# A change to a kernel

A Trainium2 kernel in raw Bass. Each change is traced through the code before it is run; then its result is given, and at the end why.

## The inputs

From the reference program:

~~~python
kernel_name = 'mk_decoder_preln_d1_seqx_r8_85ac7c'
~~~

The reference program's inputs, by name, type and shape:

~~~text
x: float32 [4, 256, 128]
ctx_1024: float32 [4, 1601, 128]
mask_Bx1xSxS2_ff0: float32 [4, 1, 256, 1601]
L0_attn_w_qkv: float32 [3072, 128]
L0_attn_w_proj: float32 [128, 1024]
L0_attn_b_proj: float32 [128]
L0_xattn_wo_w: float32 [128, 128]
L0_xattn_wo_b: float32 [128]
L0_ffn_Wgate: float32 [128, 8]
L0_ffn_bgate: float32 [8]
L0_ffn_W1: float32 [8, 128, 256]
L0_ffn_b1: float32 [8, 256]
L0_ffn_W2: float32 [8, 128, 256]
L0_ffn_b2: float32 [8, 256]
L0_ffn_Wg: float32 [8, 256, 256]
L0_ffn_bg: float32 [8, 256]
L0_ffn_Wl: float32 [8, 256, 256]
L0_ffn_bl: float32 [8, 256]
L0_ffn_W3: float32 [8, 256, 128]
L0_ffn_b3: float32 [8, 128]
~~~

## The kernel

This version passes the check below. Parts that the changes do not touch are left out, as marked.

~~~python
import concourse.bass as bass
from concourse import mybir
from contextlib import ExitStack
F32 = mybir.dt.float32
BF16 = mybir.dt.bfloat16
I16 = mybir.dt.int16
U32 = mybir.dt.uint32
ALU = mybir.AluOpType
ACT = mybir.ActivationFunctionType
AX = mybir.AxisListType
RMAX = bass.bass_isa.ReduceOp.max
B, S, D = 4, 256, 128
T = B * S
NT = T // 128
S2 = 1601
KT = (S2 + 127) // 128
KFULL = S2 // 128
KTAIL = S2 - KFULL * 128
H, DH = 16, 64
HP = H // 2
XD = D // H
HG = H // 4
NE, FF = 8, 256
NG = 2 * HG
FXP = 4096.0
NUDGE = 1.0 + 2.0 ** -22
# ... lines 27 to 33 stand in the diff
SHIFT = KROWS
SROWS = KROWS + 3
BURST = 12
GROUPS = B * HG
STEPS = KT * GROUPS
PAIRS = STEPS
CHUNK = 512
REST = S2 - 3 * CHUNK
# ... lines 42 to 51 left out
def maxima_after(p):
    s, late = divmod(p - (KT - 1) - SETTLED, KT)
# ... lines 54 to 60 left out
def slot_table():
# ... lines 62 to 75 left out
    return {key: n for n, key in enumerate(order)}
# ... lines 77 to 79 left out
class Chain:
    def __init__(self, eng, sem):
        self.eng, self.sem, self.base, self.n = eng, sem, 0, 0
    def step(self, ins):
        self.n += 1
        ins.then_inc(self.sem, 1)
        self.eng.wait_ge(self.sem, self.base + self.n)
# ... lines 87 to 93 left out
    def after(self, start, repetitions, steps):
        assert self.n == steps, (self.n, steps)
# ... lines 96 to 105 left out
def repeat(eng, count, body):
    body(0)
    with eng.Fori(1, count - 1) as i:
        body(i)
    body(count - 1)
def decoder_layer(nc, x, ctx_in, mask, w_qkv, w_proj, b_proj, wo_w, wo_b, Wgate, bgate,
                  W1, b1, W2, b2, Wg, bg, Wl, bl, W3, b3, out):
    stack = ExitStack()
    with stack:
# ... lines 115 to 120 left out
        x1 = sb("x1", [128, NT, D])
        acc = x_in
# ... lines 123 to 143 left out
        o16 = sb("o16", [128, S], I16)
# ... lines 145 to 149 left out
        mask_hi = sb("mask_hi", [128, 8])
        mask_any = sb("mask_any", [128, 1])
# ... lines 152 to 165 left out
        qstack_01 = sb("qstack_01", [128, 2, HP, S], BF16)
        mask_sb = sb("mask_sb", [128, 2, S2])
# ... lines 168 to 171 left out
        wpT = sb("wpT", [128, HP, D])
        region_k = sb("region_k", [128, 8 * S2])
        kstack = region_k[:, :].bitcast(BF16).rearrange("p (u h k) -> p u h k", u=2, h=HP)
        ctxT = region_k[:, 0:4 * S2].rearrange("p (u k) -> p u k", u=4)
        kparts = region_k[:, 4 * S2:7 * S2].bitcast(BF16).rearrange("p (u i k) -> p u i k", u=2, i=3)
        region_p = sb("region_p", [128, 8 * S2])
        at = 0
        def cut(region, size):
            nonlocal at
            at += size
            return region[:, at - size:at]
        qf = cut(region_p, T)
        kf = cut(region_p, T)
        vf = cut(region_p, T).rearrange("p (t e) -> p t e", t=NT)
        qkv16 = cut(region_p, 3 * T // 2).bitcast(I16).rearrange("p (c t) -> p c t", c=3)
        dot16 = cut(region_p, T).bitcast(I16).rearrange("p (u k) -> p u k", u=2)
        dotf = cut(region_p, T).bitcast(I16).rearrange("p (u k) -> p u k", u=2)
        expd = cut(region_p, 2 * T).rearrange("p (u k) -> p u k", u=2)
        attn_h = cut(region_p, 2 * T).rearrange("p (u k) -> p u k", u=2)
        attn = expd
        attnT = cut(region_p, T)
        assert at <= 8 * S2
        at = 0
        mask_odd = cut(region_p, 2 * S2).rearrange("p (u k) -> p u k", u=2)
        pT = cut(region_p, 2 * 3 * CHUNK).rearrange("p (u c) -> p u c", u=2)
        v_odd = cut(region_p, KT * (H * VW + 32 - VW)).rearrange("p (t c) -> p t c", t=KT)
        xoT = cut(region_p, HG * S).rearrange("p (g q) -> p g q", g=HG)
# ... lines 199 to 207 stand in the diff
        assert at <= 8 * S2
        at = 0
        x1s = cut(region_p, 2 * 512).rearrange("p (f t) -> p f t", f=2)
        zed = cut(region_p, 4 * 512).rearrange("p (u f t) -> p u f t", u=2, f=2)
        silu = cut(region_p, 2 * 512).rearrange("p (f t) -> p f t", f=2)
        ogl = cut(region_p, 4 * 512).rearrange("p (u f t) -> p u f t", u=2, f=2)
        region_g = sb("region_g", [128, HP * T])
        oT = region_g[:, :].rearrange("p (h t) -> p h t", h=HP)
        at = 0
        w1_sb = cut(region_g, 2 * FF).rearrange("p (u f) -> p u f", u=2)
        w2_sb = cut(region_g, 2 * FF).rearrange("p (u f) -> p u f", u=2)
        wg_sb = cut(region_g, 4 * FF).rearrange("p (u k f) -> p u k f", u=2, k=2)
        wl_sb = cut(region_g, 4 * FF).rearrange("p (u k f) -> p u k f", u=2, k=2)
        w3_sb = cut(region_g, 4 * D).rearrange("p (u k f) -> p u k f", u=2, k=2)
        qnat_123 = cut(region_g, 6 * HP * 64).bitcast(BF16).rearrange("p (t h r) -> p t h r", t=6, h=HP)
        qstack_3 = cut(region_g, HP * S // 2).bitcast(BF16).rearrange("p (h q) -> p h q", h=HP)
# ... lines 224 to 229 stand in the diff
        x_loaded = sem("x_loaded")
        small_loaded = sem("small_loaded")
        wproj_loaded = sem("wproj_loaded")
        ctx_loaded = [sem("ctx_loaded_even"), sem("ctx_loaded_odd")]
        wnat_loaded = sem("wnat_loaded")
        mask_loaded = [sem("mask_loaded_0"), sem("mask_loaded_1")]
        keys_loaded = [sem("keys_loaded_even"), sem("keys_loaded_odd")]
        ones_loaded = sem("ones_loaded")
# ... lines 238 to 259 left out
        xn_made = sem("xn_made")
# ... lines 261 to 276 left out
        o_made = sem("o_made")
        proj_mm = sem("proj_mm")
        x1_made = sem("x1_made")
        qpads_made = sem("qpads_made")
        qhigh_made = sem("qhigh_made")
# ... lines 282 to 286 left out
        probe_made = sem("probe_made")
# ... lines 288 to 291 left out
        any_made = sem("any_made")
# ... lines 293 to 324 left out
        def ctx_load(eng, b, home, signal):
            eng.dma_start(home[:, 0:KFULL, :],
                          ctx_in[b, 0:KFULL * 128, :].rearrange("(t p) d -> p t d", p=128)).then_inc(signal, 16)
            eng.dma_start(home[0:KTAIL, KFULL, :], ctx_in[b, KFULL * 128:S2, :]).then_inc(signal, 16)
# ... lines 329 to 335 left out
        def _(sp):
            sp.dma_start(x_in[:, :, :], x_tiles).then_inc(x_loaded, 16)
            sp.dma_start(wnat[:, :, :], w_rows[0:128, :, :]).then_inc(wnat_loaded, 16)
            sp.dma_start(x1[:, :, :].rearrange("p t d -> p (t d)"), w_proj).then_inc(wproj_loaded, 16)
# ... lines 340 to 344 left out
            for n, v in enumerate((b1, b2, bg, bl)):
# ... lines 346 to 354 left out
            def image_store(k):
                sp.wait_ge(kparts_made, k + 1)
                for p, (i, j) in enumerate(PRODUCTS):
                    for a in range(2):
                        sp.dma_start(kimg[CTX_ORDER[k], 64 * a + 8 * p:64 * a + 8 * p + 8, :, :].rearrange("d h k -> h d k"),
# ... lines 360 to 371 left out
            for hp in range(4, HP):
                weights_load(hp)
            def ones_load(u):
                for a in range(2):
                    sp.dma_start(kstack[64 * a + SHIFT:64 * a + SROWS, u, :, :],
                                 ones.unsqueeze(1).broadcast_to([SROWS - SHIFT, HP, S2])).then_inc(ones_loaded, 16)
# ... lines 378 to 382 left out
            def shift_load(s):
                b, g = divmod(s, HG)
# ... lines 385 to 388 left out
            for s in range(GROUPS):
                shift_load(s)
                b, g = divmod(s, HG)
# ... lines 392 to 398 left out
            sp.dma_start(out_tiles, acc[:, :, :]).then_inc(out_written, 16)
            sp.wait_ge(out_written, 16)
        @block.gpsimd
        def _(pool):
            chain = Chain(pool, pool_step)
            chain.step(pool.memset(ident[:, :], 0.0))
# ... lines 405 to 412 left out
            chain.step(pool.memset(v_aug[:, :, :], 1.0))
            def split(parts, rest, src, signal):
                for i in range(3):
                    if i < 2:
                        chain.step(pool.tensor_copy(parts[:, i, :], src))
                        chain.step(pool.tensor_tensor(rest, src, parts[:, i, :], ALU.subtract))
                        src = rest
                    else:
                        pool.tensor_copy(parts[:, i, :], src).then_inc(signal, 1)
            def move_values(nat, home, signal):
                for rows, tiles in ((128, slice(0, KFULL)), (KTAIL, slice(KFULL, KT))):
                    dst = home[0:rows, tiles, 0:H * VW].rearrange("p t (h c) -> p t h c", h=H)
                    src = nat[0:rows, tiles, :].rearrange("p t (h c) -> p t h c", h=H)
                    pool.tensor_copy(dst[:, :, :, 0:XD], src).then_inc(signal, 1)
            for k, b in enumerate(CTX_ORDER):
                pool.wait_ge(ctxT_made, 2 * k + 2)
                if k >= 2:
                    pool.wait_ge(kimg_written[k % 2], 224)
# ... lines 431 to 460 stand in the diff
                pool.wait_ge(mask_loaded[t], 16 * (b + 1))
                tile = masks[b % 2][:, t, :]
                pool.tensor_scalar(tile, tile, LOWEST, None, ALU.max).then_inc(mclamp_made, 1)
            def split_maxima(s):
                pool.wait_ge(nmax_made, s + 1)
                if s >= 2:
                    pool.wait_ge(slot_done, SLOT["maxima", s - 2] + 1)
                part = nparts[:, s % 2, :].rearrange("p (a i r) -> p a i r", a=2, i=3)
                src, rest = (home[:, s % 2, :].rearrange("p (a r) -> p a r", a=2) for home in (nmax, nrest))
                chain.step(pool.tensor_copy(part[:, :, 0, :], src))
                chain.step(pool.tensor_tensor(rest, src, part[:, :, 0, :], ALU.subtract))
                chain.step(pool.tensor_copy(part[:, :, 1, :], rest))
                chain.step(pool.tensor_tensor(rest, rest, part[:, :, 1, :], ALU.subtract))
# ... lines 474 to 480 stand in the diff
                return qn_later[:, :, :, 8 * p:8 * p + 8]
            chain.step(pool.tensor_copy(rows_of(0), xn_later))
            chain.step(pool.tensor_tensor(xn_later, xn_later, rows_of(0), ALU.subtract))
            pool.tensor_copy(rows_of(3), rows_of(0)).then_inc(qnat_made[1], 1)
            pool.tensor_copy(rows_of(5), rows_of(0)).then_inc(qnat_made[1], 1)
            chain.step(pool.tensor_copy(rows_of(1), xn_later))
            chain.step(pool.tensor_tensor(xn_later, xn_later, rows_of(1), ALU.subtract))
            pool.tensor_copy(rows_of(4), rows_of(1)).then_inc(qnat_made[1], 1)
# ... lines 489 to 495 stand in the diff
            pool.wait_ge(ctx_loaded[1], 64)
            for s in range(1, GROUPS):
                split_maxima(s)
# ... lines 499 to 505 stand in the diff
                if b + 1 < B and g == 2:
                    if b:
                        pool.wait_ge(v_loaded, 32 * b)
                        pool.wait_ge(xpv_mm, KT * HG * b)
                    move_values(v_next, v_heads[(b + 1) % 2], v_moved)
                    if b + 2 < B:
                        pool.wait_ge(v_moved, 2 * (b + 2))
                        ctx_load(pool, b + 2, v_next, v_loaded)
        @block.tensor
        def _(pe):
            pe.wait_ge(ident_made, 1)
            pe.wait_ge(wproj_loaded, 16)
            wproj_nat = x1[:, :, :].rearrange("p t d -> p (t d)")
            for n in range(HP):
                last = pe.transpose(pair[3][:, n * 128:(n + 1) * 128], wproj_nat[:, n * 128:(n + 1) * 128], ident[:, :])
            last.then_inc(wproj_T, 1)
            def ctx_transposes(k, pairs):
                pe.wait_ge(ctx_loaded[k % 2], 32 * (k // 2 + 1))
                for half, tiles in enumerate((range(0, 8), range(8, KT))):
# ... lines 525 to 527 left out
                    for t in tiles:
# ... lines 529 to 532 left out
            def xn_transposes(n, home, tiles):
                pe.wait_ge(xn_made, n)
                for i, t in enumerate(range(*tiles)):
                    last = pe.transpose(home[:, i * 128:(i + 1) * 128], xn[:, t, :], ident[:, :])
                last.then_inc(xn_T, 1)
            ctx_transposes(0, (0, 1))
            xn_transposes(1, pair[2], (0, NT))
# ... lines 540 to 572 left out
            def dots(hp, b):
# ... lines 574 to 577 left out
                for h in range(2):
                    rows = slice(64 * h, 64 * h + 64)
                    for t in range(2):
                        last = pe.matmul(pair[0][:, h * 512 + t * 256:h * 512 + (t + 1) * 256],
                                         qf[rows, b * S + t * 128:b * S + (t + 1) * 128],
                                         kf[rows, b * S:(b + 1) * S], start=True, stop=True)
# ... lines 584 to 614 left out
            def head_pair(hp):
                first, last = (isinstance(hp, int) and hp == end for end in (0, HP - 1))
                for b in range(B):
# ... lines 618 to 620 left out
                        project_v(hp + 1)
                        attn_values(hp, 1)
                    if b + 2 < B or not last:
                        dots(*batch_of(hp, b, 2))
                    if b < 2 and not last:
                        project_qk(hp + 1, b)
                    if (b or not first) and (b != 2 or last):
                        attn_values(*batch_of(hp, b, -1))
# ... lines 629 to 636 stand in the diff
                    pe.wait_ge(qpads_made, 1)
                else:
                    pe.wait_ge(qnat_made[1], 5)
                    pe.wait_ge(qpads_made, 2)
                wait(pe, qstack_made, b - 1)
                for t in range(2):
                    for h in range(HP):
                        c = h * S + t * 128
# ... lines 645 to 659 stand in the diff
                              identb[:, :].unsqueeze(1).broadcast_to([128, 4, 128]), start=True, stop=True)
            def chunks(p, masked):
                n, (s, c), home = SLOT["chunks", p], divmod(p, KT), pair[SLOT["chunks", p] % 2]
                b, g = divmod(s, HG)
                if g == 0 and c == 0:
                    pe.wait_ge(keys_loaded[b % 2], 32 * (b // 2 + 1))
                    pe.wait_ge(qstack_made, b + 1)
                    if masked:
                        pe.wait_ge(mclamp_made, 2 * b + 2)
                wait(pe, slot_done, n - 1)
                def one(a, r, at, k0, size):
                    j, q = divmod(r, 2)
                    out_ = home[:, a * 512 + at:a * 512 + at + size]
                    last = pe.matmul(out_, qstack[b][64 * a:64 * a + KROWS, 2 * g + j, q * 128:(q + 1) * 128],
                                     kstack[64 * a:64 * a + KROWS, b % 2, 2 * g + j, k0:k0 + size], start=True, stop=True)
                    if masked:
                        last = pe.matmul(out_, ident[:, :], masks[b % 2][:, q, k0:k0 + size], start=False, stop=True,
# ... lines 677 to 696 left out
            def tile_scores(e, masked):
                wait(pe, expt_made, e - 1)
                for n in halves(e):
                    s, t = divmod(n // 2, KT)
                    if t == 0:
                        if s == 0:
                            pe.wait_ge(ones_loaded, 64)
                        pe.wait_ge(shift_loaded, 32 * (s + 1))
                for j in range(2):
                    for n in halves(e):
                        (s, t), a = divmod(n // 2, KT), n % 2
                        b, g = divmod(s, HG)
                        rows = 128 if t < KFULL else KTAIL
                        keys = slice(t * 128, t * 128 + rows)
                        last = pe.matmul(st_bank[n % 3][0:rows, j * 256:(j + 1) * 256],
                                         kstack[64 * a:64 * a + SROWS, b % 2, 2 * g + j, keys],
# ... lines 713 to 720 left out
            def tile_values(m):
                s, t = divmod(m, KT)
                b, g = divmod(s, HG)
# ... lines 724 to 729 left out
                for j in range(2):
                    for a in range(2):
                        n, h = 2 * m + a, 2 * a + j
                        c, k = VW * (HP * a + 2 * g + j), n % 3 * CHUNK + j * S
                        last = pe.matmul(pair[3][32 * h:32 * h + 32, 512 + s % 2 * S:512 + (s % 2 + 1) * S],
                                         v_heads[b % 2][0:rows, t, c:c + 32], pT[0:rows, n // 3 % 2, k:k + S],
                                         start=(t == 0), stop=(t == KT - 1))
                last.then_inc(xpv_mm, 1)
            def finish_tiles(b, piece, home):
                n = SLOT["finish", b, piece]
                wait(pe, slot_done, n - 1)
                if piece == 0:
                    pe.wait_ge(xoT_made, HG * (b + 1))
                    for t in range(2):
                        for g in range(HG):
                            last = pe.transpose(home[:, t * 512 + g * 128:t * 512 + (g + 1) * 128],
                                                xoT[:, g, t * 128:(t + 1) * 128], ident[:, :])
                    last.then_inc(slot_full, 1)
                elif piece == 1:
                    pe.wait_ge(slot_done, SLOT["finish", b, 0] + 1)
                    for t in range(2):
                        last = pe.transpose(home[:, t * 128:(t + 1) * 128], cnat[:, t, :], ident[:, :])
                    last.then_inc(slot_full, 1)
                else:
                    pe.wait_ge(slot_done, SLOT["finish", b, 1] + 1)
                    for t in range(2):
                        last = pe.matmul(home[:, t * 128:(t + 1) * 128], cT[:, t * 128:(t + 1) * 128], woT[:, :],
                                         start=True, stop=True)
                    last.then_inc(slot_full, 1)
            def cross_attention(masked):
                for p in range(LEAD):
                    pair_of_chunks(p, masked)
                    if p == QUERIES_AT:
                        for b in range(1, B):
                            queries_T(b, pair[2 + (b + 1) % 2])
# ... lines 765 to 767 left out
                for e in range(EVENTS + 1):
# ... lines 769 to 771 left out
                        if event_of(2 * m + 1) == e - 1:
                            tile_values(m)
                    if e < EVENTS:
                        for p in pairs_at(e):
                            pair_of_chunks(p, masked)
                        if finish_at(e):
                            b, piece = finish_at(e)
# ... lines 779 to 786 stand in the diff
                cross_attention(False)
            with pe.Else():
                cross_attention(True)
            def up(m, f, u, c, r):
                if c == 0 and f == 0:
                    pe.wait_ge(wexp_loaded[u], 80 * (r + 1))
                wait(pe, z_made, 2 * m + f - 1)
                for n, w in enumerate((w1_sb, w2_sb)):
# ... lines 795 to 797 left out
            def gate_linear(m, half, u, c):
                pe.wait_ge(z_made, 2 * m + 2)
                wait(pe, ogl_made, 2 * m + half)
                for n, w in enumerate((wg_sb, wl_sb)):
# ... lines 802 to 810 left out
                        last = pe.matmul(pair[3][:, c * 512 + t * 128:c * 512 + (t + 1) * 128],
                                         ogl[:, c, f, t * 128:(t + 1) * 128], w3_sb[:, u, f, :],
                                         start=(f == 0), stop=(f == 1))
                last.then_inc(y_mm, 1)
            finish_tiles(B - 1, 0, pair[2])
            pe.wait_ge(xnT_made, 2)
            up(0, 0, 0, 0, 0)
# ... lines 818 to 824 stand in the diff
                                 start=True, stop=True)
            last.then_inc(gate_mm, 1)
            def weights_transposes():
                pe.wait_ge(comb_made, 1)
                pe.wait_ge(z_made, 4 * NE - 1)
                for t in range(NT):
                    last = pe.transpose(pair[0][0:NE, t * 128:(t + 1) * 128], comb[:, :, t], ident[:, :])
# ... lines 832 to 856 left out
        def _(act):
            act.wait_ge(wproj_T, 1)
            act.activation(wpT[:, :, :].rearrange("p h d -> p (h d)"), pair[3][:, :], ACT.Copy).then_inc(wpT_made, 1)
            def ctx_move(k, pairs):
                for half, size in enumerate((1024, S2 - 1024)):
                    act.wait_ge(ctx_T, 2 * k + half + 1)
                    act.activation(ctxT[:, k, half * 1024:half * 1024 + size], pair[pairs[half]][:, 0:size],
                                   ACT.Copy).then_inc(ctxT_made, 1)
            def std_of(n, tiles=(0, NT)):
                act.wait_ge(var_made, n)
                act.activation(std[:, slice(*tiles)], var_eps[:, slice(*tiles)], ACT.Sqrt).then_inc(std_made, 1)
            def xn_move(n, home, src):
                act.wait_ge(xn_T, n)
                act.activation(home, src, ACT.Copy).then_inc(xnT_made, 1)
            std_of(1)
# ... lines 872 to 903 left out
            def mask_probe(u, slot):
                act.wait_ge(probe_loaded[slot], 16 * (u + 1) if slot == 0 else 16)
                column = mask_hi[:, u:u + 1] if isinstance(u, int) else mask_hi[:, bass.ds(u, 1)]
                act.activation(mask_sb[:, slot, :], mask_sb[:, slot, :], ACT.Abs, accum_out=column).then_inc(probe_made, 1)
# ... lines 908 to 912 left out
            def head_pair(hp):
                first, last = (isinstance(hp, int) and hp == end for end in (0, HP - 1))
                for b in range(B):
# ... lines 916 to 918 left out
                    if b or not first:
                        attn_move(*batch_of(hp, b, -1))
                    if b == 2 and not last:
                        round_qkv(hp + 1, 2)
                    if b + 2 < B or not last:
                        round_dots(*batch_of(hp, b, 2))
                    if b < 2 and not last:
# ... lines 926 to 942 stand in the diff
            std_of(2, OUT_TILES[0])
            act.wait_ge(qhigh_made, 1)
            act.activation(rows_of(3), rows_of(0), ACT.Copy).then_inc(qnat_made[0], 1)
            act.activation(rows_of(5), rows_of(0), ACT.Copy).then_inc(qnat_made[0], 1)
            act.wait_ge(qmid_made, 1)
            act.activation(rows_of(4), rows_of(1), ACT.Copy).then_inc(qnat_made[0], 1)
# ... lines 949 to 954 stand in the diff
            def tile_exp(e):
                first, last = halves(e)[0], halves(e)[-1]
                rows = 128 if first // 2 % KT < KFULL or last // 2 % KT < KFULL else KTAIL
                k, size = first % 3 * CHUNK, CHUNK * (last + 1 - first)
                act.wait_ge(st_mm, e + 1)
                wait(act, xpv_mm, (last - 6) // 2 + 1)
                home = pair[2] if e % 2 == 0 else st_bank[2]
                act.activation(pT[0:rows, first // 3 % 2, k:k + size], home[0:rows, 0:size], ACT.Exp).then_inc(expt_made, 1)
            def group_move(s):
                act.wait_ge(xpv_mm, KT * (s + 1))
                if s >= HG:
                    act.wait_ge(slot_full, SLOT["finish", s // HG - 1, 0] + 1)
                act.activation(xoT[:, s % HG, :], pair[3][:, 512 + s % 2 * S:512 + (s % 2 + 1) * S], ACT.Copy).then_inc(xoT_made, 1)
            for e in range(EVENTS):
                tile_exp(e)
                for s in range(GROUPS - 1):
# ... lines 971 to 977 stand in the diff
                wait(act, z_made, 2 * m + f - 1)
                act.wait_ge(up_mm, 2 * m + f + 1)
                bias = bias_T[:, bass.ds(2 * e + f, 1)]
                settle(act, act_tally, m)
                act.activation(x1s[:, f, :], pair[f][:, 0:512], ACT.Identity,
                               bias=bias).then_inc(x1s_made, 1)
            def gate_silu(m, half, e):
                wait(act, ogl_made, 2 * m + half - 1)
                act.wait_ge(gl_mm, 2 * m + half + 1)
                bias = bias_T[:, bass.ds(32 + 2 * e + half, 1)]
                settle(act, act_tally, m)
                act.activation(silu[:, half, :], pair[2][:, 0:512], ACT.Silu,
                               bias=bias).then_inc(silu_made, 1)
# ... lines 991 to 997 stand in the diff
            act.activation(gw[:, :, 1], gw[:, :, 0], ACT.Exp).then_inc(gexp_made, 1)
            def two_experts(r):
                more = not isinstance(r, int) or r + 1 < NE // 2
                for u in range(2):
                    for c in range(2):
                        m, e = 4 * r + 2 * u + c, 2 * r + u
                        final = (u, c) == (1, 1) and not more
                        if final:
                            act.wait_ge(comb_T, 1)
                            act.activation(combT[:, :, :].rearrange("e t p -> e (t p)"), pair[0][0:NE, :],
                                           ACT.Copy).then_inc(combT_made, 1)
                        for half in range(2):
                            gate_silu(m, half, e)
                            if not final:
                                up_bias(m + 1, half, e + c)
            repeat(act, NE // 2, two_experts)
# ... lines 1014 to 1020 stand in the diff
                for t in range(*tiles):
                    last = dve.bn_aggr(meanvar[:, t, :], stats[:, t, :])
# ... lines 1023 to 1033 stand in the diff
            def truncate(out_, floor16):
                return dve.scalar_tensor_tensor(out_, floor16, 0.0, floor16, ALU.is_lt, ALU.add)
            dve.wait_ge(x_loaded, 16)
            layer_norm(1, x_in)
            dve.wait_ge(small_loaded, 16 * 11)
            chain.step(dve.tensor_scalar(bproj_fx[:, :], bproj_bc[:, :], FXP * NUDGE, -0.5, ALU.mult, ALU.add))
            def make_qkv(hp, c):
                dve.wait_ge(qkv_rounded, 3 * hp + c + 1)
# ... lines 1042 to 1045 left out
                home = (qf, kf, vf)[c]
                src = qkv16[:, c, :] if c < 2 else qkv16[:, c, :].rearrange("p (t e) -> p t e", t=NT)
                truncate(home, src).then_inc(qkv_made, 1)
# ... lines 1049 to 1053 left out
            def make_attn(hp, b):
                s = B * hp + b
                dve.wait_ge(exp_made, s + 1)
                chain.step(dve.tensor_scalar(esum4k[:, :], esum[:, b % 2, :], 1.0 / (FXP * NUDGE), None, ALU.mult))
                chain.step(dve.reciprocal(rnorm[:, :], esum4k[:, :]))
# ... lines 1059 to 1061 left out
                chain.step(last)
                dve.tensor_scalar(attn[:, b % 2, :], attn_h[:, b % 2, :], MAGIC, MAGIC, ALU.add,
                                  ALU.subtract).then_inc(attn_made, 1)
            def make_o(hp, b):
                s = B * hp + b
                wait(dve, o_made, s)
                dve.wait_ge(pv_mm, s + 1)
                dve.tensor_scalar(o16[:, :], pair[3][:, 512:768], NUDGE / FXP, -0.5, ALU.mult, ALU.add).then_inc(o_rounded, 1)
                dve.wait_ge(o_rounded, s + 1)
                home = oT[:, hp, b * S:(b + 1) * S] if isinstance(hp, int) else \
                    region_g[:, bass.ds(hp * T + b * S, S)]
                truncate(home, o16[:, :]).then_inc(o_made, 1)
            for c in range(3):
                make_qkv(0, c)
            make_dots(0, 0)
            start, steps = chain.base + chain.n, 3 * B
            def head_pair(hp):
                chain.repetition(start, hp, steps)
                first, last = (isinstance(hp, int) and hp == end for end in (0, HP - 1))
# ... lines 1081 to 1086 stand in the diff
                    if b or not first:
                        make_o(*batch_of(hp, b, -1))
                    if b == 1 and not last:
                        make_qkv(hp + 1, 1)
                    if b == 0 and not first:
# ... lines 1092 to 1118 stand in the diff
                dve.tensor_copy(rows_of(1), xn_0).then_inc(qmid_made, 1)
# ... lines 1120 to 1130 stand in the diff
                    wait(dve, nmax_made, s - 1)
                both = pair[n % 2][:, :].rearrange("p (a k) -> p a k", a=2)
                units = smax[:, s % 2, :, :].rearrange("p (a r) c -> p a r c", a=2)
                dve.wait_ge(slot_full, n + 1)
                if c < KT - 1:
                    dve.tensor_reduce(units[:, :, c // 3, c % 3], both, AX.X, ALU.max).then_inc(slot_done, 1)
                else:
                    dve.tensor_reduce(units[:, :, :, 3], both[:, :, 0:4 * REST].rearrange("p a (r k) -> p a r k", r=4),
                                      AX.X, ALU.max).then_inc(slot_done, 1)
                    dve.wait_ge(slot_done, n + 1)
                    wait(dve, nparts_made, s - 1)
                    dve.tensor_reduce(nmax[:, s % 2, :], smax[:, s % 2, :, :], AX.X, ALU.max, negate=True).then_inc(nmax_made, 1)
# ... lines 1143 to 1152 left out
            def finish_tiles(b, piece, home):
                n = SLOT["finish", b, piece]
                if piece == 0:
                    dve.wait_ge(slot_full, n + 1)
                    heads = home[:, :].rearrange("p (t h c) -> p t h c", t=2, h=H)
                    chain.step(dve.reciprocal(rsum_x[:, :, :], heads[:, :, :, XD]))
                    dve.tensor_tensor(cnat.rearrange("p t (h c) -> p t h c", h=H), heads[:, :, :, 0:XD],
                                      rsum_x[:, :, :].unsqueeze(3).broadcast_to([128, 2, H, XD]), ALU.mult).then_inc(slot_done, 1)
                elif piece == 1:
                    dve.wait_ge(slot_full, n + 1)
                    dve.tensor_copy(cT, home[:, 0:S]).then_inc(slot_done, 1)
                else:
                    dve.wait_ge(slot_full, n + 1)
                    wait(dve, x2_made, b)
                    dve.tensor_tensor(xo2, home[:, 0:S].rearrange("p (t d) -> p t d", t=2),
                                      wob_bc[:, :].unsqueeze(1).broadcast_to([128, 2, D]), ALU.add).then_inc(slot_done, 1)
                    dve.wait_ge(slot_done, n + 1)
                    dve.scalar_tensor_tensor(acc[:, 2 * b:2 * b + 2, :], xo2, 0.0, x1[:, 2 * b:2 * b + 2, :], ALU.max,
                                             ALU.add).then_inc(x2_made, 1)
            for p in range(LEAD):
                pair_of_chunks(p)
            for e in range(EVENTS):
                for p in pairs_at(e):
                    pair_of_chunks(p)
                if finish_at(e):
                    b, piece = finish_at(e)
# ... lines 1179 to 1185 stand in the diff
                dve.scalar_tensor_tensor(zed[:, c, f, :], pair[f][:, 512:1024], bias_T[:, bass.ds(16 + 2 * e + f, 1)],
                                         x1s[:, f, :], ALU.add, ALU.mult).then_inc(z_made, 1)
            def ogl_of(m, half, e, c):
                dve.wait_ge(silu_made, 2 * m + half + 1)
                wait(dve, y_mm, m - 1)
                dve.scalar_tensor_tensor(ogl[:, c, half, :], pair[2][:, 512:1024], bias_T[:, bass.ds(48 + 2 * e + half, 1)],
                                         silu[:, half, :], ALU.add, ALU.mult).then_inc(ogl_made, 1)
            def add_expert(m, e, c):
                dve.wait_ge(y_mm, m + 1)
                wait(dve, y_added, m - 1)
                weight = comb[:, :, :].rearrange("p e t -> p (e t)")
                for t in range(4):
                    last = dve.scalar_tensor_tensor(acc[:, 4 * c + t, :], pair[3][:, c * 512 + t * 128:c * 512 + (t + 1) * 128],
                                                    weight[:, bass.ds(e * NT + 4 * c + t, 1)], acc[:, 4 * c + t, :],
                                                    ALU.mult, ALU.add)
                last.then_inc(y_added, 1)
            finish_tiles(B - 1, 0, pair[2])
            zed_of(0, 0, 0, 0)
# ... lines 1204 to 1210 stand in the diff
                                         bgate_bc[:, :].unsqueeze(1).broadcast_to([128, NT, NE]), ALU.add))
            for t in range(NT):
                last = dve.max(gtop[:, t, :], gate[:, t, :])
            chain.step(last)
            dve.tensor_tensor(gw[:, :, 0], gtop[:, :, 1], gtop[:, :, 0], ALU.subtract).then_inc(gdiff_made, 1)
            for t in range(NT):
                last = dve.max_index(gidx[:, t, :], gtop[:, t, :], gate[:, t, :])
            chain.step(last)
            chain.step(dve.tensor_copy(gidf[:, :, :], gidx[:, :, :]))
            dve.wait_ge(gexp_made, 1)
            chain.step(dve.tensor_scalar(gw[:, :, 2], gw[:, :, 1], 1.0, None, ALU.add))
            chain.step(dve.reciprocal(gw[:, :, 3], gw[:, :, 2]))
            chain.step(dve.tensor_tensor(gw[:, :, 2], gw[:, :, 1], gw[:, :, 3], ALU.mult))
# ... lines 1224 to 1228 left out
            chain.step(last)
# ... lines 1230 to 1232 left out
            chain.step(last)
            dve.tensor_tensor(comb[:, :, :].rearrange("p e t -> p t e"), pick[:, 0, :, :], pick[:, 1, :, :],
                              ALU.add).then_inc(comb_made, 1)
            def two_experts(r):
                more = not isinstance(r, int) or r + 1 < NE // 2
                for u in range(2):
                    for c in range(2):
# ... lines 1240 to 1245 left out
                        if final:
                            dve.wait_ge(b3_mm, 1)
                            dve.wait_ge(y_added, 2 * NE - 1)
                            dve.tensor_tensor(acc[:, :, :], acc[:, :, :], pair[1][:, :].rearrange("p (t d) -> p t d", t=NT),
# ... lines 1250 to 1271 left out
~~~

## The check

Each version is built for the chip and then run in the instruction-level simulator with its race detector on. The run must end, and the outputs must be finite and agree with the reference within bounds. A version can fail by a data race, a semaphore race, a deadlock, NaN or inf, wrong values, a read of memory that it has not written, or a refusal by the build. The simulator fills memory that was never written with NaN and refuses most reads of bytes that still belong to an earlier tile.

## Change 1, to the kernel above

~~~diff
--- before.py
+++ after.py
@@ -27,7 +27,7 @@
 LN_EPS = 1e-5
 LOWEST = -3.0e38
 MAGIC = 1.5 * 2.0 ** 23
-OUT_TILES = ((0, S // 128), (S // 128, NT))
+OUT_TILES = ((0, S // 128), (S // 128, NT - S // 128), (NT - S // 128, NT))
 FFN_TILES = ((0, NT - S // 128), (NT - S // 128, NT))
 PRODUCTS = ((0, 0), (1, 0), (2, 0), (0, 1), (1, 1), (0, 2), (1, 2))
 KROWS = 8 * 7
@@ -199,9 +199,11 @@
         cnat = cut(region_p, 2 * D).rearrange("p (t d) -> p t d", t=2)
         cT = cut(region_p, S)
         xo2 = cut(region_p, 2 * D).rearrange("p (t d) -> p t d", t=2)
-        qnat_0 = cut(region_p, 2 * HP * 64).bitcast(BF16).rearrange("p (t h r) -> p t h r", t=2, h=HP)
         qstack_2 = cut(region_p, HP * S // 2).bitcast(BF16).rearrange("p (h q) -> p h q", h=HP)
         assert at <= 8 * S2
+        at = 8 * S2 - 1024
+        assert 2 * HP * 64 == 1024
+        qnat_0 = cut(region_p, 2 * HP * 64).bitcast(BF16).rearrange("p (t h r) -> p t h r", t=2, h=HP)
         ones = region_p[:, 8 * S2 - 1024:8 * S2].bitcast(BF16)[0:SROWS - SHIFT, 0:S2]
         masks = (mask_sb, mask_odd)
         v_heads = (v_aug, v_odd)
@@ -224,6 +226,7 @@
         qstack = (qstack_01[:, 0, :, :], qstack_01[:, 1, :, :], qstack_2, qstack_3)
         pair = [stack.enter_context(nc.psum_tensor(f"pair{i}", [128, 1024], F32)) for i in range(4)]
         st_bank = (pair[2][:, 0:512], pair[2][:, 512:1024], pair[3][:, 0:512])
+        out_home = (pair[2][:, 0:256], pair[2][:, 512:1024], pair[3][:, 0:256])
         def qkv_home(hp, c):
             return pair[(2, 0, 1)[c]] if isinstance(hp, int) and hp == 0 else pair[2]
         kimg = nc.dram_tensor("kimg", (B, 128, HP, S2), BF16, kind="Internal").ap()
@@ -431,30 +434,27 @@
                 split(kparts[:, k % 2, :, :], ctxT[:, k, :], ctxT[:, k, :], kparts_made)
             move_values(v_nat, v_aug, v_moved)
             pool.wait_ge(v_moved, 2)
-            def keys_load(b):
-                for a in range(2):
-                    pool.dma_start(kstack[64 * a:64 * a + KROWS, b % 2, :, :],
-                                   kimg[b, 64 * a:64 * a + KROWS, :, :]).then_inc(keys_loaded[b % 2], 16)
+            def keys_load(b, a):
+                pool.dma_start(kstack[64 * a:64 * a + KROWS, b % 2, :, :],
+                               kimg[b, 64 * a:64 * a + KROWS, :, :]).then_inc(keys_loaded[b % 2], 16)
             def probe_load(u, slot):
                 pool.dma_start(mask_sb[:, slot, :], mask_tiles[u // 2, u % 2]).then_inc(probe_loaded[slot], 16)
             probe_load(0, 0)
             probe_load(NT - 1, 1)
             for k in range(2):
                 pool.wait_ge(kimg_written[k], 448)
-            keys_load(0)
-            keys_load(1)
             for u in range(1, NT - 1):
                 pool.wait_ge(probe_made, u)
                 probe_load(u, 0)
+                if u <= 2 * 2:
+                    keys_load(*divmod(u - 1, 2))
             def mask_load(b):
                 for t in range(2):
                     pool.dma_start(masks[b % 2][:, t, :], mask_tiles[b, t]).then_inc(mask_loaded[t], 16)
             pool.wait_ge(probe_made, NT)
             mask_load(0)
-            pool.wait_ge(o_made, B * HP)
+            pool.wait_ge(ones_loaded, 64)
             pool.memset(qnat_0.rearrange("p t h (a r) -> p (t h) a r", a=2)[:, :, :, KROWS:64], 0.0).then_inc(qpads_made, 1)
-            pool.wait_ge(proj_mm, 2)
-            pool.memset(qnat_123.rearrange("p t h (a r) -> p (t h) a r", a=2)[:, :, :, KROWS:64], 0.0).then_inc(qpads_made, 1)
             pool.wait_ge(any_made, 1)
             pool.partition_all_reduce(mask_flag[:, :], mask_any[:, :], 128, RMAX).then_inc(flag_made, 1)
             def mask_clamp(b, t):
@@ -474,7 +474,9 @@
                 pool.tensor_copy(part[:, :, 2, :], rest).then_inc(nparts_made, 1)
             for t in range(2):
                 mask_clamp(0, t)
-            pool.wait_ge(xn_made, 3)
+            pool.wait_ge(proj_mm, len(OUT_TILES))
+            pool.memset(qnat_123.rearrange("p t h (a r) -> p (t h) a r", a=2)[:, :, :, KROWS:64], 0.0).then_inc(qpads_made, 1)
+            pool.wait_ge(xn_made, 1 + len(OUT_TILES))
             xn_later = xn[:, 2:NT, :].rearrange("p t (h a d) -> p (t h) a d", a=2, d=XD)
             qn_later = qnat_123.rearrange("p t h (a r) -> p (t h) a r", a=2)
             def rows_of(p):
@@ -489,7 +491,7 @@
             pool.tensor_copy(rows_of(6), rows_of(1)).then_inc(qnat_made[1], 1)
             pool.tensor_copy(rows_of(2), xn_later).then_inc(qnat_made[1], 1)
             split_maxima(0)
-            pool.wait_ge(x1_made, 2)
+            pool.wait_ge(x1_made, len(OUT_TILES))
             mask_load(1)
             pool.memset(v_odd, 1.0).then_inc(v_odd_set, 1)
             pool.wait_ge(v_odd_set, 1)
@@ -499,7 +501,8 @@
                 b, g = divmod(s, HG)
                 if 1 <= b < B - 1 and g == 0:
                     pool.wait_ge(st_mm, event_of(2 * KT * HG * b - 1) + 1)
-                    keys_load(b + 1)
+                    for a in range(2):
+                        keys_load(b + 1, a)
                     mask_load(b + 1)
                 if b + 1 < B and g in (1, 2):
                     mask_clamp(b + 1, g - 1)
@@ -629,8 +632,19 @@
                     attn_transposes(hp, b)
                     if first and b:
                         ctx_transposes(b, (2, 2))
+                    if last and b == 2:
+                        project_out(0)
+            def project_out(c):
+                first, end = OUT_TILES[c]
+                pe.wait_ge(o_made, B * (HP - 1) + end // 2)
+                for i, t in enumerate(range(first, end)):
+                    for n in range(HP):
+                        last = pe.matmul(out_home[c][:, i * 128:(i + 1) * 128], oT[:, n, t * 128:(t + 1) * 128],
+                                         wpT[:, n, :], start=(n == 0), stop=(n == HP - 1))
+                last.then_inc(proj_mm, 1)
             repeat(pe, HP, head_pair)
             attn_values(HP - 1, B - 1)
+            project_out(1)
             def queries_T(b, home):
                 if b == 0:
                     pe.wait_ge(qnat_made[0], 5)
@@ -645,15 +659,8 @@
                         last = pe.transpose(home[:, :].bitcast(BF16)[:, c:c + 128],
                                             qnat_0[:, t, h, :] if b == 0 else qnat_123[:, 2 * (b - 1) + t, h, :], identb[:, :])
                 last.then_inc(q_T, 1)
-            pe.wait_ge(o_made, B * HP)
-            for c, tiles in enumerate(OUT_TILES):
-                for i, t in enumerate(range(*tiles)):
-                    if c and t == NT - 1:
-                        queries_T(0, pair[2])
-                    for n in range(HP):
-                        last = pe.matmul(pair[1 - c][:, i * 128:(i + 1) * 128], oT[:, n, t * 128:(t + 1) * 128],
-                                         wpT[:, n, :], start=(n == 0), stop=(n == HP - 1))
-                last.then_inc(proj_mm, 1)
+            queries_T(0, pair[0])
+            project_out(2)
             def burst(bank):
                 for _ in range(BURST):
                     pe.matmul(bank.rearrange("k (j q) -> k j q", j=4), identb[:, :],
@@ -779,8 +786,7 @@
                             finish_tiles(b, piece, pair[SLOT["finish", b, piece] % 2])
                     if e == X2_AT + 4:
                         pe.wait_ge(slot_done, SLOT["maxima", GROUPS - 1] + 1)
-                        xn_transposes(4, pair[0], FFN_TILES[0])
-            pe.wait_ge(x1_made, 2)
+                        xn_transposes(5, pair[0], FFN_TILES[0])
             pe.wait_ge(flag_made, 1)
             flag = pe.value_load(mask_flag[0:1, :].bitcast(U32))
             with pe.If(flag == 0):
@@ -818,7 +824,7 @@
             finish_tiles(B - 1, 1, pair[3][:, 0:256])
             finish_tiles(B - 1, 2, pair[3][:, 256:512])
             up(0, 1, 0, 0, 0)
-            xn_transposes(5, pair[2], FFN_TILES[1])
+            xn_transposes(6, pair[2], FFN_TILES[1])
             pe.wait_ge(xnT_made, 3)
             for t in range(NT):
                 last = pe.matmul(pair[3][:, t * NE:(t + 1) * NE], xnT[:, t * 128:(t + 1) * 128], wgate[:, :],
@@ -926,17 +932,19 @@
                         round_qkv(hp + 1, b)
                     if first and b:
                         ctx_move(b, (2, 2))
+                    if last and b == 0:
+                        mask_probe(HP - 1, 1)
+                    if last and b == 2:
+                        mask_probe(HP - 2, 0)
                 if not first and not last:
                     mask_probe(hp - 1, 0)
             repeat(act, HP, head_pair)
             attn_move(HP - 1, B - 1)
-            mask_probe(HP - 2, 0)
-            mask_probe(HP - 1, 1)
             def queries_move(b):
                 if b == 2:
                     act.wait_ge(ones_loaded, 64)
                 act.wait_ge(q_T, b + 1)
-                home = pair[2 + (b + 1) % 2 if b else 2]
+                home = pair[2 + (b + 1) % 2 if b else 0]
                 act.activation(qstack[b], home[:, :].bitcast(BF16).rearrange("p (h q) -> p h q", h=HP), ACT.Copy).then_inc(qstack_made, 1)
             def rows_of(p):
                 return qnat_0.rearrange("p t h (a r) -> p (t h) a r", a=2)[:, :, :, 8 * p:8 * p + 8]
@@ -949,6 +957,7 @@
             act.activation(rows_of(6), rows_of(1), ACT.Copy).then_inc(qnat_made[0], 1)
             queries_move(0)
             std_of(3, OUT_TILES[1])
+            std_of(4, OUT_TILES[2])
             for b in range(1, B):
                 queries_move(b)
             act.activation(warm[:, :], var_eps[:, 0:1], ACT.Exp)
@@ -971,7 +980,7 @@
                     if e == event_of(2 * KT * (s + 1) - 1) + 1:
                         group_move(s)
                 if e == X2_AT:
-                    std_of(4, FFN_TILES[0])
+                    std_of(5, FFN_TILES[0])
                 if e == X2_AT + 6:
                     xn_move(2, xnT[:, 0:128 * FFN_TILES[0][1]], pair[0][:, 0:128 * FFN_TILES[0][1]])
             def up_bias(m, f, e):
@@ -991,7 +1000,7 @@
             group_move(GROUPS - 1)
             act.wait_ge(mclamp_made, 2 * B)
             up_bias(0, 0, 0)
-            std_of(5, FFN_TILES[1])
+            std_of(6, FFN_TILES[1])
             up_bias(0, 1, 0)
             xn_move(3, xnT[:, 128 * FFN_TILES[1][0]:T], pair[2][:, 0:T - 128 * FFN_TILES[1][0]])
             act.wait_ge(gdiff_made, 1)
@@ -1014,7 +1023,7 @@
         @block.vector
         def _(dve):
             chain = Chain(dve, dve_step)
-            def layer_norm(n, src, tiles=(0, NT)):
+            def layer_norm(n, src, tiles=(0, NT), meanwhile=None):
                 for t in range(*tiles):
                     last = dve.bn_stats(stats[:, t, :], src[:, t, :])
                 chain.step(last)
@@ -1023,11 +1032,13 @@
                 chain.step(last)
                 cut_ = slice(*tiles)
                 dve.tensor_scalar(var_eps[:, cut_], meanvar[:, cut_, 1], LN_EPS, None, ALU.add).then_inc(var_made, 1)
+                if meanwhile:
+                    meanwhile()
                 dve.wait_ge(std_made, n)
                 chain.step(dve.reciprocal(rstd[:, cut_], std[:, cut_]))
                 for t in range(*tiles):
                     out_, in_ = xn[:, t, :], src[:, t, :]
-                    if n in (2, 3):
+                    if n in (2, 3, 4):
                         out_, in_ = out_.rearrange("p (h a d) -> p a h d", a=2, d=XD), in_.rearrange("p (a h d) -> p a h d", a=2, d=XD)
                     last = dve.tensor_scalar(out_, in_, meanvar[:, t, 0:1], rstd[:, t:t + 1], ALU.subtract, ALU.mult)
                 last.then_inc(xn_made, 1)
@@ -1081,6 +1092,10 @@
                 for b in range(B):
                     if b + 1 < B or not last:
                         make_dots(*batch_of(hp, b, 1))
+                    if last and b == B - 1:
+                        dve.wait_ge(probe_made, NT)
+                        dve.tensor_reduce(mask_any[:, :], mask_hi[:, :], AX.X, ALU.max,
+                                          apply_absolute_value=True).then_inc(any_made, 1)
                     make_attn(hp, b)
                     if b == 1 and not last:
                         make_qkv(hp + 1, 0)
@@ -1092,27 +1107,28 @@
                         make_qkv(hp, 2)
             repeat(dve, HP, head_pair)
             chain.after(start, HP, steps)
-            make_o(HP - 1, B - 1)
             def attention_out(c):
                 tiles = slice(*OUT_TILES[c])
                 tokens = slice(128 * tiles.start, 128 * tiles.stop)
-                count, size = tiles.stop - tiles.start, tokens.stop - tokens.start
+                count = tiles.stop - tiles.start
                 floor16 = qkv16[:, 0, tokens].rearrange("p (t d) -> p t d", t=count)
                 dve.wait_ge(proj_mm, c + 1)
-                chain.step(dve.scalar_tensor_tensor(floor16, pair[1 - c][:, 0:size].rearrange("p (t d) -> p t d", t=count),
+                chain.step(dve.scalar_tensor_tensor(floor16, out_home[c].rearrange("p (t d) -> p t d", t=count),
                                                     NUDGE, bproj_fx[:, :].unsqueeze(1).broadcast_to([128, count, D]),
                                                     ALU.mult, ALU.add))
                 chain.step(truncate(xn[:, tiles, :], floor16))
                 dve.scalar_tensor_tensor(x1[:, tiles, :], xn[:, tiles, :], 1.0 / FXP, x_in[:, tiles, :], ALU.mult,
                                          ALU.add).then_inc(x1_made, 1)
                 dve.wait_ge(x1_made, c + 1)
-                layer_norm(2 + c, x1, OUT_TILES[c])
                 if c:
+                    layer_norm(2 + c, x1, OUT_TILES[c])
                     return
+                layer_norm(2, x1, OUT_TILES[0], lambda: make_o(HP - 1, B - 1))
                 xn_0 = xn[:, tiles, :].rearrange("p t (h a d) -> p (t h) a d", a=2, d=XD)
                 def rows_of(p):
                     return qnat_0.rearrange("p t h (a r) -> p (t h) a r", a=2)[:, :, :, 8 * p:8 * p + 8]
                 dve.wait_ge(xn_made, 2)
+                dve.wait_ge(ones_loaded, 64)
                 dve.tensor_copy(rows_of(0), xn_0).then_inc(qhigh_made, 1)
                 dve.wait_ge(qhigh_made, 1)
                 chain.step(dve.tensor_tensor(xn_0, xn_0, rows_of(0), ALU.subtract))
@@ -1120,11 +1136,9 @@
                 dve.wait_ge(qmid_made, 1)
                 chain.step(dve.tensor_tensor(xn_0, xn_0, rows_of(1), ALU.subtract))
                 dve.tensor_copy(rows_of(2), xn_0).then_inc(qnat_made[0], 1)
-            dve.wait_ge(probe_made, NT)
-            dve.tensor_reduce(mask_any[:, :], mask_hi[:, :], AX.X, ALU.max,
-                              apply_absolute_value=True).then_inc(any_made, 1)
             attention_out(0)
             attention_out(1)
+            attention_out(2)
             def chunk_maxima(p):
                 n, (s, c) = SLOT["chunks", p], divmod(p, KT)
                 if c == 0:
@@ -1179,7 +1193,7 @@
                     finish_tiles(b, piece, pair[SLOT["finish", b, piece] % 2])
                 if e == X2_AT:
                     dve.wait_ge(x2_made, B - 1)
-                    layer_norm(4, acc, FFN_TILES[0])
+                    layer_norm(5, acc, FFN_TILES[0])
             def zed_of(m, f, e, c):
                 dve.wait_ge(x1s_made, 2 * m + f + 1)
                 wait(dve, gl_mm, 2 * m - 2)
@@ -1204,7 +1218,7 @@
             finish_tiles(B - 1, 1, pair[3][:, 0:256])
             finish_tiles(B - 1, 2, pair[3][:, 256:512])
             dve.wait_ge(x2_made, B)
-            layer_norm(5, acc, FFN_TILES[1])
+            layer_norm(6, acc, FFN_TILES[1])
             zed_of(0, 1, 0, 0)
             dve.wait_ge(gate_mm, 1)
             chain.step(dve.tensor_tensor(gate[:, :, :], pair[3][:, 0:NT * NE].rearrange("p (t e) -> p t e", t=NT),
~~~

### Trace

1. Hunks in order.
- `OUT_TILES` becomes (0,2),(2,6),(6,8).
- `qnat_0` moves to the last 1024 columns of `region_p`, over `ones`; `qstack_2` moves down.
- `out_home` is new: pair[2] first bank, pair[2] second bank, pair[3] first bank.
- Pool: `keys_load` is split by `a` and spread over the probe loop; the pads memsets wait on `ones_loaded` 64 and `proj_mm` 3; `xn_made` and `x1_made` counts become 4 and 3.
- PE: `project_out` is called inside the last head pair, after the loop, and after `queries_T(0, pair[0])`; the wait on `x1_made` is dropped; transposes are renumbered 5 and 6.
- ACT: two probes move into the last head pair; `queries_move(0)` reads pair[0]; a fourth `std_of` is added.
- DVE: the mask reduction moves to the last b = 3; `make_o(7, 3)` runs inside layer norm 2; attention_out runs three times.

2. Space in `region_p`. The first phase takes 1024·3 + 1536 + 1024·2 + 2048·2 + 1024 = 11776 columns. The tail starts at 12808 − 1024 = 11784, so `qnat_0` misses `attnT` by 8 columns. In the second phase `qstack_2` only moves down by 1024, since `qnat_0` used to stand before it. The old total was asserted to fit in 12808, so the new end of `qstack_2` is at most 11784 and it cannot touch `qnat_0`. It may cover `attnT`; the ACT writes it after `q_T` 3, which the PE raises after its last `attn_values`. `qnat_0` overlaps neither `attnT` nor `qstack_2`.

3. Does `qnat_0` overwrite `ones` before the DMAs read it? Four DMAs in `ones_load` give 64. Pool waits `ones_loaded` 64 before the memset. The DVE has `dve.wait_ge(ones_loaded, 64)` before `rows_of(0)`. ACT rows 3, 5, 4, 6 follow `qhigh_made` or `qmid_made`. All writers are covered. The wait before `ones_load` on the SP is left out; the printed lines before it are weight loads for the head pairs, which finish without `qnat_0`.

4. PSUM for `project_out(0)`. It runs at hp = 7, b = 2, and writes pair[2] columns 0:256. The last earlier user of pair[2] is the value projection of hp 7, rounded by the ACT during hp 6. PE waits `o_made` ≥ 28 + 1 = 29, raised by `make_o(7,0)` at DVE b = 1. That comes after `make_qkv(7, 2)` at b = 0, which waited on `qkv_rounded`. So the ACT read is finished. No qkv of hp 8 exists, because those calls are under `not last`.

5. `project_out(1)` waits 28 + 3 = 31; `make_o(7,2)` occurs at DVE b = 3, needing `pv_mm` 31, which PE raises at its b = 3. It writes pair[2] 512:1024, four tiles of 128, one bank. DVE meanwhile reads 0:256 in the other bank. The PSUM page puts collisions at bank and quadrant, so these do not collide. `project_out(2)` waits 32 and writes pair[3] bank 0; the value products that DVE reads are in columns 512:768, bank 1, and that read is finished by `o_made` 32 anyway.

6. Could the new order deadlock? PE: project 0, project 1, `queries_T(0)`, project 2. `queries_T(0)` needs `qnat_made[0]` 5 and `qpads_made` 1. DVE attention_out(0) needs `proj_mm` 1, then raises `var_made` 2, then runs `make_o(7,3)` needing `pv_mm` 32, raised by `attn_values(7,3)` before project 1. `make_o` does not wait on the ACT's std. ACT reaches `std_of(2)` after `attn_move(7,3)`, independent of DVE's later work. The five increments are four from ACT and one from DVE. PE then continues and project 2 sees `o_made` 32. DVE attention_out(1) needs `proj_mm` 2, already issued before `queries_T(0)`. ACT `std_of(3)` and `std_of(4)` come after `queries_move(0)`, whose `q_T` 1 precedes project 2. There is no cycle.

7. Probes. For hp 1..6 the ACT probes u = 0..5, so `probe_made` reaches 6. At hp 7, b = 0, it probes u = 7 from slot 1, giving 7; its load was issued first. Pool at u = 6 waits `probe_made` ≥ 6, met only once u = 5 has been read, and loads slot 0. ACT at b = 2 waits 16·7 = 112, which is seven loads into slot 0. Count 8 follows. DVE waits 8 at b = 3 before `make_attn`; ACT's b = 2 work needs only DVE's earlier iterations. The reduction is outside `chain.step`, so the 3·B assertion is unchanged. `mask_load(0)` still follows count 8.

8. Keys: u = 1..4 gives divmod pairs (0,0),(0,1),(1,0),(1,1), the same four DMAs, all after both `kimg_written` waits. Each parity still gets 32 for the first wait.

9. Removed Pool wait on `o_made` 32: `qnat_0` no longer lies on first-phase data. `qnat_123` lies on `oT`; its memset waits `proj_mm` 3, so every projection has finished reading. `mask_load(1)` and the `v_odd` memset wait `x1_made` 3, after the DVE has read `qkv16` in all three calls. The SP's expert weight loads into `region_g` are left out. If they come in the group loop, `shift_load(0)` needs the split maxima, which Pool makes after `proj_mm` 3.

10. Renumbering. `xn_made` counts 1, then 2, 3, 4, then 5 and 6; PE waits 5 and 6, Pool 4. `std_of` 1..6 matches `layer_norm` 1..6 and `var_made`. The permuted layout covers `n in (2, 3, 4)`, all three output pieces, and Pool reads tiles 2..7. `out_home[c]` widths 256, 512, 256 match counts 2, 4, 2.

11. The dropped PE wait on `x1_made`. Chunk 0 into pair[0] waits `qstack_made` 1, so `queries_move(0)` has read pair[0]. Pair[1] was last read by earlier ACT work. `queries_T(1, pair[2])` and `queries_T(2, pair[3])` wait `qnat_made[1]` 5, which follows `xn_made` 4, hence every DVE read of `out_home`. `queries_T(3, pair[2])` waits `qstack_made` 2, the move of b = 1. The bank given to `burst` is in left-out lines; if it were pair[2] or pair[3] before the queries, it could race with attention_out(1) or (2). The printed lines do not show that.

12. Operand legality: DVE takes one PSUM input in attention_out; the others are SBUF. Each bank holds consecutive accumulation groups that finish one at a time, so the clear of the written bits by the next group harms none. `project_out` is defined before `repeat` calls the body.

13. Weighing: no printed line closes into a fault. The riskiest new access is `qnat_0` over `ones` while the first phase lives, closed by the `ones_loaded` 64 waits and the 8-column gap. The residual risk is the unseen bursts, now that pair[2] and pair[3] carry outputs. The forecast is a pass.

Verdict before the run: it passes the check (chance of passing: 80 in 100).

### Result

The version passed the check. It also gave the right result on a Trainium2 chip.

## Why change 1 passed

A near version failed with a data race:

~~~text
RaceCondition: Single-core race (core 0)
WRITE(region_p) without proper synchronization with prior op READ(region_p) that updates ones_loaded to 64, but this WRITE only waited on ones_loaded >= 0. The prior op is SDMA packets on HWDGE queue of SP (qSPDynamicHW) engines 0,1,2 (#88 on engine 0).
Prior Instruction I-156 :  SP DMACopy out=[dt.bfloat16@region_k_set+3086728:[[25616, 3], [1601, 8], [1, 1601]]] in=[dt.bfloat16@region_p_set+23568:[[25616, 3], [0, 8], [1, 1601]]] queue=qSPDynamicHW mode=Copy oob_is_err=True cce_op=AluOpType.bypass single_packet=False ant_dge_precooked=False  update:S[ones_loaded]+=16
[cut]
~~~

From that version to this one:

~~~diff
--- before.py
+++ after.py
@@ -1129,4 +1129,5 @@
                     return qnat_0.rearrange("p t h (a r) -> p (t h) a r", a=2)[:, :, :, 8 * p:8 * p + 8]
                 dve.wait_ge(xn_made, 2)
+                dve.wait_ge(ones_loaded, 64)
                 dve.tensor_copy(rows_of(0), xn_0).then_inc(qhigh_made, 1)
                 dve.wait_ge(qhigh_made, 1)
~~~

The easiest place to break is the new home of `qnat_0`. `at = 8 * S2 - 1024` puts it at column 11784 of `region_p`, exactly where `ones` begins, and the SP's four `ones_load` DMAs read those bytes into `kstack`.

Nothing else makes DVE follow those DMAs. The Pool memset of the pads waits `pool.wait_ge(ones_loaded, 64)`, but DVE does not wait on `qpads_made` before `rows_of(0)`. `dve.wait_ge(xn_made, 2)` counts DVE's own work. The added `dve.wait_ge(ones_loaded, 64)` closes it, and ACT's copies follow through `qhigh_made` and `qmid_made`.

The near version lacks that one line. Its message names the read, a DMACopy from `region_p_set+23568`, which is 2 × 11784 in bf16 elements, over 3 partitions. It says the write "only waited on ones_loaded >= 0". The writer is not named; likely it is the copy into `rows_of(0)`.

The deciding rule comes from the message, and the DMA page agrees: a DMA's bytes are settled only when its semaphore has its full count, here 4 × 16 = 64. The near version on a chip: not run.

The trace in hindsight. The forecast was right. Step 3 decided it: it asked whether `qnat_0` overwrites `ones` before the DMAs read it, and found each writer ordered after them: Pool by its own wait, DVE by the wait that the near version lacks, and ACT through DVE's semaphores. Step 2's sum recounts to 11776 against 11784, a gap of 8 columns.

Steps 3, 9 and 11 leaned partly on left-out lines: what precedes `ones_load`, where the expert weight loads stand, what last read pair[1], and which bank `burst` takes. The simulator pass settles those for its race detector; it does not by itself settle them for the chip, where only the right result of a run is known.

To carry over. When a buffer is moved onto bytes that a DMA still reads, check that every engine writing the new buffer has itself waited, directly or through another semaphore, for that DMA's full count; a wait on one writer's engine does not cover another.
